# A change to a kernel

A Trainium2 kernel in raw Bass. Each change is traced through the code before it is run; then its result is given, and at the end why.

## The inputs

From the reference program:

~~~python
kernel_name = 'mk_xattn_ffn_d2_seqx_r8_c9b1b0'
~~~

The reference program's inputs, by name, type and shape:

~~~text
x: float32 [4, 512, 128]
ctx_768: float32 [4, 77, 96]
L0_xattn_Wq: float32 [128, 128]
L0_xattn_bq: float32 [128]
L0_xattn_Wk: float32 [96, 128]
L0_xattn_bk: float32 [128]
L0_xattn_Wv: float32 [96, 128]
L0_xattn_bv: float32 [128]
L0_xattn_Wo: float32 [128, 128]
L0_xattn_bo: float32 [128]
L0_ffn_Ws1: float32 [128, 64]
L0_ffn_Ws2: float32 [64, 128]
L0_ffn_W1: float32 [8, 128, 64]
L0_ffn_W2: float32 [8, 64, 128]
L0_ffn_Wr: float32 [128, 8]
L1_xattn_Wq: float32 [128, 128]
L1_xattn_bq: float32 [128]
L1_xattn_Wk: float32 [96, 128]
L1_xattn_bk: float32 [128]
L1_xattn_Wv: float32 [96, 128]
L1_xattn_bv: float32 [128]
L1_ffn_Ws: float32 [128, 8]
L1_ffn_bs: float32 [8]
L1_ffn_W1: float32 [8, 128, 512]
L1_ffn_b1: float32 [8, 512]
L1_ffn_W2: float32 [8, 512, 128]
L1_ffn_b2: float32 [8, 128]
~~~

## The kernel

This version passes the check below. Parts that the changes do not touch are left out, as marked.

~~~python
from contextlib import ExitStack
import numpy as np
import concourse.bass as bass
from concourse import mybir
F32 = mybir.dt.float32
BF16 = mybir.dt.bfloat16
F16 = mybir.dt.float16
I32 = mybir.dt.int32
U16 = mybir.dt.uint16
ALU = mybir.AluOpType
ACT = mybir.ActivationFunctionType
X = mybir.AxisListType.X
P = 128
B, T, D = 4, 512, 128
J = T // P
NT = B * J
NK, DC = 77, 96
H = 16
HD = D // H
HK = H * NK
G = 4
GH = H // G
GK = GH * NK
GC = -(-GK // P)
CW = -(-GK // GC)
CH = G * GC
WINDOW = max(c * CW % NK for c in range(GC)) + CW
GD = GH * HD
E, F = 8, 512
FC = F // P
CAP = B * T // E
SH = CAP // P
F0 = 64
EPS = 1e-5
CLAMP = 1e4
PART_MAX = 256.0
ROW = D + E
BITS = 30
HEAD_GROUPS = ((0, 6), (6, 6), (12, 4))
FAST, SLOTS = 2, CH
SKIP = 2
FIRST = float(np.array([((1 << FAST * SKIP) - 1) << (BITS - FAST * SKIP)], np.int32).view(np.float32)[0])
def chunk_rows(c):
    return min(CW, GK - c * CW)
def constants():
    r = np.arange(P)
# ... lines 47 to 56 left out
    before = (same & (r[:, None] % NT < r[None] % NT)).astype(np.float32)
# ... lines 58 to 68 left out
    cbits = np.broadcast_to(bits.reshape(1, -1), (P, bits.size))
    return {"c_f32": np.concatenate([c32, own, part_mask], 1).copy(), "c_bf16": c16, "c_neg": neg16, "c_rows": crow,
            "c_bits": np.ascontiguousarray(cbits)}
def program(nc, a, out):
    NSTEP = BITS // FAST
    K = 1 << FAST
    with ExitStack() as ctx:
        def sb(name, shape, dt=F32):
            return ctx.enter_context(nc.sbuf_tensor(name, shape, dt))
        def sem(name):
            return ctx.enter_context(nc.semaphore(name))
        gather_rows = nc.dram_tensor("gather_rows", (B * T, ROW), F32).ap()
        psum = ctx.enter_context(nc.psum_tensor("psum", [P, 8, 512], F32))
        bank = [psum[:, i, :] for i in range(8)]
        NV = GC * GD
# ... lines 84 to 92 left out
        ident16, prefix, before, ones16, same16 = (c16[:, i * P:(i + 1) * P] for i in range(5))
# ... lines 94 to 109 left out
        x = sb("x", [P, NT, D])
        res = sb("res", [P, NT, D])
        ctx_in = sb("ctx_in", [NK, B, DC])
        ctxT = sb("ctxT", [DC + 1, B, WINDOW])
# ... lines 114 to 120 left out
        k_stack = sb("k_stack", [P, B, G, GH, NK], F16)
        q_hi = sb("q_hi", [P, 2, T], F16)
        q_lo = sb("q_lo", [P, 2, T], F16)
        q_stack = sb("q_stack", [P, B, G, T], F16)
        v8 = sb("v8", [P, B, GC, G, GD])
        mrow = sb("mrow", [P, 2, J, H], BF16)
        mT = sb("mT", [P, 2, T], BF16)
        pT = sb("pT", [P, 2, CH, T])
        stats = sb("stats", [P, 4, J, 6])
        mv = sb("mv", [P, 4, J, 2])
        ve = sb("ve", [P, 4, J])
        rstd = sb("rstd", [P, 4, J])
        half_neg = sb("half_neg", [P, J])
        xn = sb("xn", [P, 3, J, D])
        xnT = sb("xnT", [P, 4, T])
        rden = sb("rden", [P, T])
        reach = sb("reach", [P, B])
        attT = sb("attT", [P, T])
        hid = sb("hid", [F0, T])
        hid2 = sb("hid2", [F0, T])
        top0 = sb("top0", [P, NT, E])
        q1T = sb("q1T", [P, T])
        p1 = sb("p1", [P, J, NK])
        m1 = sb("m1", [P, 2, J])
        den1 = sb("den1", [P, 2, J])
        r1 = sb("r1", [P, 2, J])
        p1T = sb("p1T", [NK, T])
        xrow = sb("xrow", [P, 2, J, ROW])
        lg = sb("lg", [P, 2, J, E])
        lm = sb("lm", [P, 2, J])
# ... lines 151 to 179 left out
        def logits(ps):
            return ps[:, 0:J * E].rearrange("p (j e) -> p j e", j=J)
        v_ps = prep_ps[0:CW, 0:GC * D]
        mT_ps = prep_ps[0:H, 0:256].bitcast(BF16)
# ... lines 184 to 190 left out
        out_base, out_add = sem("out_base"), sem("out_add")
        rows_out = [sem(f"rows_out{b}") for b in range(B)]
        got = [sem(f"got{e}") for e in range(E)]
        ones_set, ctxT_ps_done, ctxT_done = sem("ones_set"), sem("ctxT_ps_done"), sem("ctxT_done")
# ... lines 195 to 202 left out
        var_done = [sem(f"var_done{n}") for n in range(4)]
        rstd_done = [sem(f"rstd_done{n}") for n in range(4)]
        xn_done = [sem(f"xn_done{n}") for n in range(4)]
        xnT_ps_done = [sem(f"xnT_ps_done{n}") for n in range(4)]
        xnT_done = [sem(f"xnT_done{n}") for n in range(4)]
        q_ps_done = sem("q_ps_done")
# ... lines 209 to 219 left out
        chosen_done, chosenT_ps_done, pre_done, base_ps_done, cumx_done, idx_ps_done, idx_done = (
            sem(n) for n in ("chosen_done", "chosenT_ps_done", "pre_done", "base_ps_done", "cumx_done", "idx_ps_done", "idx_done"))
        xinT_ps_done, xinT_done, h_ps_done, gelu_done, y_ps_done, y_done = (
            sem(n) for n in ("xinT_ps_done", "xinT_done", "h_ps_done", "gelu_done", "y_ps_done", "y_done"))
        half_set, zeroed = sem("half_set"), sem("zeroed")
        suspect_done, flag_ps_done, flag_done, turn = sem("suspect_done"), sem("flag_ps_done"), sem("flag_done"), sem("turn")
        eq_done, rank_ps_done, ld_g = sem("eq_done"), sem("rank_ps_done"), sem("ld_g")
        dve_chain, pool_chain = sem("dve_chain"), sem("pool_chain")
        UNITS = B + 1
        halves = ((0, J // 2, (bank[2], bank[3]), bank[5]), (J // 2, J, (bank[0], bank[1]), bank[7]))
        def units(t):
            return [(t, 0, J, tail1_ps, tail2_ps)] if t < B - 1 else [(t + k, *half) for k, half in enumerate(halves)]
        def layer1_slot(t, s):
            if t == B - 2 and s >= 7:
                return s + 3
            return s if t < B - 1 else s - 2
        def router1_slot(t, s):
            return s + 3 if t == B - 2 else s
        def last_unit(t):
            return t + len(units(t))
        def tokens(dram, b):
            return dram[b].rearrange("(p j) d -> p j d", j=J)
        PREFIX = (("fetch", 4), ("rstd0", 2), ("norm0", 1), ("turn0", 1), ("turned0", 1), ("query", 1), ("queried", 1), ("score", 3))
        NAN = PREFIX + (("nan", 6),)
        TILE = PREFIX + (
# ... lines 245 to 254 left out
        LOADS = 32
        NAN_N, TILE_N = sum(n for _, n in NAN), sum(n for _, n in TILE)
        AFTER_NAN = LOADS + NT * NAN_N
        FLAGGED = 5
        TURNS_ALL = AFTER_NAN + FLAGGED + NT * TILE_N
        class Turns:
            def __init__(self, eng, stages, name, at):
                self.eng, self.at, self.k = eng, at + sum(n for _, n in stages[:[m for m, _ in stages].index(name)]), 0
            def __call__(self, held=True):
                self.eng.wait_ge(turn, self.at + self.k)
                if not held and self.eng is nc.vector:
                    self.eng.memset(idle[:, 0:1], 0.0)
                if not held and self.eng is nc.gpsimd:
                    self.eng.tensor_tensor(idle[:, 1:2], half_neg[:, 0:1], half_neg[:, 0:1], ALU.add)
                self.k += 1
            def end(self, ins):
                ins.then_inc(turn, 1)
# ... lines 272 to 274 left out
        for name, n in (("w", HK + CW), ("kbd", HK), ("wT", CH * P), ("x", D), ("n", D), ("nT", D), ("q", D), ("att", D), ("h", D),
                        ("v8", GC * D), ("v1", D), ("k1", NK + 1), ("row", ROW), ("stats", 6), ("mv", 2), ("ve", 1),
                        ("rstd", 1), ("m", H), ("den", H), ("lg", E), ("top", E), ("sel", E), ("a", E), ("b", E), ("one", 4)):
            spans[name] = arena0[:, at:at + n]
            at += n
# ... lines 280 to 302 left out
        def prefix_stages(eng, stages, at, i):
            if eng is nc.vector:
# ... lines 305 to 312 left out
                go(); go.end(eng.tensor_scalar(spans["q"], bank[1][:, 0:P], b_q[:, 0:1], None, ALU.add))
            if eng is nc.gpsimd:
                layer_rstd(eng, Turns(eng, stages, "rstd0", at))
            if eng is nc.tensor:
# ... lines 317 to 327 left out
        def layer_stats(eng, go):
            go(); go.end(eng.bn_stats(spans["stats"], spans["x"]))
            go(held=False); go.end(eng.bn_aggr(spans["mv"], spans["stats"]))
        def layer_rstd(eng, go):
            go(held=False); go.end(eng.tensor_scalar(spans["ve"], spans["mv"][:, 1:2], EPS, None, ALU.add))
            go(); go.end(eng.tensor_tensor(spans["rstd"], spans["ve"], half_neg[:, 0:1], ALU.pow))
        def normalised(eng, go, to):
            go(); go.end(eng.tensor_scalar(to, spans["x"], spans["mv"][:, 0:1], spans["rstd"], ALU.subtract, ALU.mult))
        def find_nan(eng, i):
            at = LOADS + i * NAN_N
            prefix_stages(eng, NAN, at, i)
            if eng is nc.vector:
                go = Turns(eng, NAN, "nan", at)
                w = spans["w"][:, 0:HK]
                for g, (h0, n) in enumerate(HEAD_GROUPS):
                    go(); go.end(eng.tensor_copy(w[:, h0 * NK:(h0 + n) * NK], bank[2 + g][:, 0:n * NK]))
                go(); go.end(eng.tensor_tensor(w, w, w, ALU.is_equal))
                go(); go.end(eng.tensor_reduce(spans["one"][:, 0:1], w, X, ALU.min))
                go(); go.end(eng.tensor_tensor(finite, finite, spans["one"][:, 0:1], ALU.min))
# ... lines 347 to 359 left out
        def run_tile(eng, i):
            at = AFTER_NAN + FLAGGED + i * TILE_N
            prefix_stages(eng, TILE, at, i)
            def stage(name):
                return Turns(eng, TILE, name, at)
# ... lines 365 to 432 left out
            if eng is nc.tensor:
# ... lines 434 to 440 left out
                for g in range(G):
                    for c in range(GC):
                        n, o = chunk_rows(c), c * D + g * GD
                        go(); go.end(eng.matmul(bank[0][:, g * GD:(g + 1) * GD], wT[0:n, c, g, :], spans["v8"][0:n, o:o + GD],
                                                start=(c == 0), stop=(c == GC - 1)))
                def turned(name, b, src, rows=P):
                    go = stage(name)
                    go(); go.end(eng.transpose(bank[b][0:rows, 0:P], src, ident))
                def product(name, to, lhsT, rhs):
                    go = stage(name)
                    go(); go.end(eng.matmul(to, lhsT, rhs, start=True, stop=True))
# ... lines 452 to 465 left out
            if eng is nc.scalar:
                def one(name, to, src, func=ACT.Copy, **more):
                    go = stage(name)
                    go(); go.end(eng.activation(to, src, func, **more))
# ... lines 470 to 479 left out
                one("turned2", spans["nT"], bank[0][:, 0:P])
                one("queried1", spans["q"], bank[1][:, 0:P], ACT.Identity, bias=b_q[:, 1:2])
                one("exp1", spans["w"][:, 0:NK], spans["w"][:, 0:NK], ACT.Exp)
                one("weights1_copy", spans["wT"][0:NK, 0:P], bank[1][0:NK, 0:P])
# ... lines 484 to 494 left out
        def _(sp):
# ... lines 496 to 516 left out
            def stack_queries(b):
                for r, (part, split) in enumerate(((q_hi, q_hi_done), (q_hi, q_hi_done), (q_lo, q_lo_done), (q_lo, q_lo_done))):
                    if r % 2 == 0:
                        sp.wait_ge(split, b)
                    for g in range(G):
                        sp.dma_start(q_stack[r * GD:(r + 1) * GD, b, g, :],
                                     part[g * GD:(g + 1) * GD, b % 2, :]).then_inc(q_stack_done[b], 16)
            stack_queries(1)
            for ph in range(B + 3):
# ... lines 526 to 532 left out
                if 0 <= b:
                    sp.wait_ge(prob_done, last_unit(b))
                    sp.dma_start(gather_rows[b * T:(b + 1) * T, :].rearrange("(p j) n -> p j n", j=J),
                                 xrow[:, b % 2, :, :]).then_inc(rows_out[b], 16)
                b = ph - 2
                if 0 <= b < B:
                    sp.wait_ge(res3_done, last_unit(b))
                    sp.dma_start(tokens(out, b), res[:, b * J:(b + 1) * J, :]).then_inc(out_base, 16)
            sp.wait_ge(out_base, 16 * B)
            sp.wait_ge(flag_done, 1)
# ... lines 543 to 548 left out
        def _(act):
# ... lines 550 to 554 left out
            def copy_T(n, u, ps, j0=0, j1=J):
                cols = slice(j0 * P, j1 * P)
                act.wait_ge(xnT_ps_done[n], u + 1)
                nc.scalar.copy(xnT[:, n, cols], ps[:, cols]).then_inc(xnT_done[n], 1)
            act.wait_ge(ctxT_ps_done, 1)
# ... lines 560 to 564 left out
            ins.then_inc(ctxT_done, 1)
            copy_T(0, 0, prep_ps)
            for u in range(2):
                act.wait_ge(k4_ps_done, u + 1)
                nc.scalar.activation(k_parts[:, 2 * u:2 * u + 2].rearrange("p g b k -> p g (b k)"), k4_ps[:, 2 * u:2 * u + 2, :], ACT.Copy,
                                     scale=float(HD) ** -0.5).then_inc(k_hi_done, 1)
            act.wait_ge(b_q4_done, 1)
            for u in range(2):
                act.wait_ge(q4_ps_done, u + 1)
                for g in (2 * u, 2 * u + 1):
                    ins = nc.scalar.activation(q_stack[:, 0, g, :], q4_ps[:, g, :], ACT.Identity, bias=b_q4[:, g:g + 1])
                ins.then_inc(q4_hi_done, 1)
            def q_high(b):
                act.wait_ge(q_ps_done, b)
                if b >= 3:
                    act.wait_ge(q_stack_done[b - 2], 256)
                nc.scalar.activation(q_hi[:, b % 2, :], prep_ps[:, :], ACT.Identity, bias=b_q[:, 0:1]).then_inc(q_hi_done, 1)
            copy_T(0, 1, prep_ps)
            q_high(1)
            for ph in range(B + 3):
                b = ph
                for s in range(SLOTS):
                    if b < B:
                        act.wait_ge(st_ps_done, b * CH + s + 1)
                        if b >= 2 and s == 0:
                            act.wait_ge(o_ps_done, b - 1)
                        n = chunk_rows(s // G)
                        nc.scalar.activation(pT[0:n, b % 2, s, :], ST_ps[s % 2][0:n, :], ACT.Exp).then_inc(exp_done, 1)
                    if b + 2 < B and s == 1:
                        copy_T(0, b + 2, prep_ps)
                    if b + 2 < B and s == 2:
                        q_high(b + 2)
                    if b == 0 and s == 3:
                        act.wait_ge(k1_ps_done, 1)
                        nc.scalar.copy(k1T[:].rearrange("p b k -> p (b k)"), tail2_ps[:, 0:B * NK]).then_inc(k1_done, 1)
                    if b == 0 and s == 5:
                        act.wait_ge(v1_ps_done, 1)
                        nc.scalar.copy(v1[:].rearrange("p b k -> p (b k)"), tail2_ps[0:NK, :]).then_inc(v1_done, 1)
                    if b == 0 and s == 7:
                        act.wait_ge(kT_ps_done, 1)
                        nc.scalar.activation(kT[:].rearrange("p b k -> p (b k)"), tail2_ps[:, 0:B * NK], ACT.Copy,
                                             scale=float(HD) ** -0.5).then_inc(kT_done, 1)
                    if b == 0 and s == 9:
                        act.wait_ge(b1_ps_done, 1)
                        nc.scalar.copy(b1[:], tail2_ps[:, 0:E * FC]).then_inc(b1_done, 1)
                    t = ph - 1
                    for u, j0, j1, ps, _ in units(t) if 0 <= t < B else ():
                        cols = slice(j0 * P, j1 * P)
                        if s == 7:
# ... lines 614 to 619 left out
                    t = ph - 2
                    for u, j0, j1, _, ps in units(t) if 0 <= t < B else ():
                        cols = slice(j0 * P, j1 * P)
                        if s == layer1_slot(t, 2):
                            copy_T(2, u, ps, j0, j1)
                        if s == layer1_slot(t, 3):
                            act.wait_ge(q1_ps_done, u + 1)
                            nc.scalar.activation(q1T[:, cols], ps[:, cols], ACT.Identity, bias=b_q[:, 1:2]).then_inc(q1_done, 1)
                        if s == layer1_slot(t, 5):
                            act.wait_ge(sub1_done, u + 1)
# ... lines 630 to 633 left out
                    t = ph - 3
                    for u, j0, j1, _, ps in units(t) if 0 <= t < B else ():
                        if s == router1_slot(t, 0):
                            copy_T(3, u, ps, j0, j1)
# ... lines 638 to 640 left out
            def experts(again):
                for e in range(E):
                    n = again * E + e
                    act.wait_ge(xinT_ps_done, n + 1)
                    nc.scalar.copy(xinT[:, e % 2, :], bank[e % 2][:, 0:CAP]).then_inc(xinT_done, 1)
                    if n >= 2:
                        act.wait_ge(y_ps_done, n - 1)
                    for c in range(FC):
                        act.wait_ge(h_ps_done, n * FC + c + 1)
                        nc.scalar.activation(hg[:, e % 2, c, :], bank[2 + c][:, 0:CAP], ACT.Gelu_apprx_tanh,
                                             bias=b1[:, e * FC + c:e * FC + c + 1]).then_inc(gelu_done, 1)
            act.wait_ge(b1_done, 1)
            experts(0)
# ... lines 654 to 661 left out
        def _(pe):
            def transposes(n, b, ps, j0=0, j1=J):
                src = xrow[:, b % 2, :, 0:D] if n == 3 else xn[:, n]
                for j in range(j0, j1):
                    ins = pe.transpose(ps[:, j * P:(j + 1) * P], src[:, j, :], ident)
                ins.then_inc(xnT_ps_done[n], 1)
            def prep_T(b):
                pe.wait_ge(xn_done[0], b + 1)
                if b == 1:
                    pe.wait_ge(q4_lo_done, 2)
                if b >= 2:
                    pe.wait_ge(mT_done, b - 1)
                if b >= 3:
                    pe.wait_ge(v8_done, b - 2)
                transposes(0, b, prep_ps)
            def prep_q(b):
                pe.wait_ge(xnT_done[0], b + 1)
                pe.matmul(prep_ps[:, :], w_q[:, 0, :], xnT[:, 0, :], start=True, stop=True).then_inc(q_ps_done, 1)
            def scores(b, j, groups=range(G)):
                if j == 0 and groups[0] == 0:
                    if b == 0:
                        pe.wait_ge(q4_lo_done, 2)
                    else:
                        pe.wait_ge(q_stack_done[b], 256)
                    pe.wait_ge(k_stack_done, b + 1)
# ... lines 687 to 692 left out
            def maxima_T(b, j):
                pe.wait_ge(max_done, G * (b * J + j + 1))
                if j == 0:
                    if b == 0:
                        pe.wait_ge(q_lo_done, 1)
                    pe.wait_ge(v8_done, b)
                ins = pe.transpose(mT_ps[:, j * P:(j + 1) * P], mrow[:, b % 2, j, :], ident16)
                if j == J - 1:
                    ins.then_inc(mT_ps_done, 1)
            def values(b):
                for c in range(GC):
                    o = c * CW % NK
                    ins = pe.matmul(v_ps[:, c * D:(c + 1) * D], ctxT[:, b, o:o + CW], w_kv[:, 1, :], start=True, stop=True)
                ins.then_inc(v_ps_done, 1)
            def scores_T(b, s):
                if s == 0:
                    pe.wait_ge(mT_done, b + 1)
                if b * CH + s >= 2:
                    pe.wait_ge(exp_done, b * CH + s - 1)
                c, g = s // G, s % G
                n, o = chunk_rows(c), c * CW
                pe.matmul(ST_ps[s % 2][0:n, :], k_stack[:, b, g].rearrange("p h k -> p (h k)")[:, o:o + n], q_stack[:, b, g, :],
                          start=True, stop=False)
                pe.matmul(ST_ps[s % 2][0:n, :], neg_head[:, g * GK + o:g * GK + o + n], mT[:, b % 2, :], start=False,
                          stop=True).then_inc(st_ps_done, 1)
# ... lines 718 to 762 left out
            for ph in range(B + 3):
                b = ph
                for s in range(SLOTS):
# ... lines 766 to 800 left out
                    for u, j0, j1, ps, _ in units(t) if 0 <= t < B else ():
# ... lines 802 to 810 left out
                        if s == 7:
                            pe.wait_ge(xn_done[1], u + 1)
                            transposes(1, t, ps[0], j0, j1)
                        if s == 8:
# ... lines 815 to 832 left out
                    for u, j0, j1, _, ps in units(t) if 0 <= t < B else ():
                        cols = slice(j0 * P, j1 * P)
                        if s == layer1_slot(t, 2):
                            pe.wait_ge(xn_done[2], u + 1)
                            if t == 0:
                                pe.wait_ge(b1_done, 1)
# ... lines 839 to 861 left out
                    t = ph - 3
                    for u, j0, j1, _, ps in units(t) if 0 <= t < B else ():
                        if s == router1_slot(t, 0):
                            pe.wait_ge(xn_done[3], u + 1)
                            transposes(3, t, ps, j0, j1)
                        if s == router1_slot(t, 1):
# ... lines 868 to 871 left out
            def threshold(again):
                pe.transpose(bank[7][:, 0:P], prob[:].rearrange("p e t -> p (e t)"), ident).then_inc(probT_ps_done, 1)
                for i in range(0 if again else SKIP, NSTEP):
                    pe.wait_ge(ge_done, i - SKIP + 1 + again * NSTEP)
                    pe.matmul(bank[6][:, 0:K], same16, count16[:], start=True, stop=True).then_inc(cnt_ps_done, 1)
            def indices(again):
                pe.wait_ge(pre_done, again + 1)
                pe.matmul(bank[6][:, 0:1], before, pre[:, P - 1:P], start=True, stop=True)
                pe.matmul(bank[6][:, 1:2], same16, pre[:, P - 1:P], start=True, stop=True).then_inc(base_ps_done, 1)
                for g in range(2):
                    pe.wait_ge(cumx_done, 2 * again + g + 1)
                    for h in range(SH):
                        oh = onehot[:, h * P:(h + 1) * P]
                        if g == 0:
                            pe.matmul(bank[4 + h][:, 0:E], oh, tile_rows[:], start=True, stop=True)
                        pe.matmul(bank[2 * h + g][:, :], oh, cumx[:, 4 * g:4 * g + 4, :].rearrange("p e t -> p (e t)"), start=True,
                                  stop=True).then_inc(idx_ps_done, 1)
            def rows_T(again, e):
                n = again * E + e
                pe.wait_ge(got[e], 16 * SH * (again + 1))
                if e >= 2:
                    pe.wait_ge(xinT_done, n - 1)
                else:
                    pe.wait_ge(idx_done, 2 * again + 2)
                for h in range(SH):
                    ins = pe.transpose(bank[e % 2][:, h * P:(h + 1) * P], xin[:, e, h, 0:D], ident)
                ins.then_inc(xinT_ps_done, 1)
# ... lines 899 to 941 left out
                pe.matmul(bank[7][:, E * B:E * B + E], ones16, gtb[:], start=True, stop=True).then_inc(rank_ps_done, 1)
                pe.wait_ge(chosen_done, 1)
                pe.transpose(bank[6][:, 0:P // 2].bitcast(BF16), chosen[:].rearrange("p e t -> p (e t)"), ident16).then_inc(chosenT_ps_done, 1)
                indices(1)
                experts(1)
        @block.vector
        def _(dve):
            count = [0]
            def settle(ins):
                count[0] += 1
                ins.then_inc(dve_chain, 1)
                dve.wait_ge(dve_chain, count[0])
            def ln_stats(n, src, j0=0, j1=J):
                for j in range(j0, j1):
                    ins = dve.bn_stats(stats[:, n, j, :], src[:, j, :])
                settle(ins)
                for j in range(j0, j1):
                    ins = dve.bn_aggr(mv[:, n, j, :], stats[:, n, j, :])
                ins.then_inc(var_done[n], 1)
            def ln_apply(n, u, src, dst, j0=0, j1=J):
                dve.wait_ge(rstd_done[n], u + 1)
                for j in range(j0, j1):
                    ins = dve.tensor_scalar(dst[:, j, :], src[:, j, :], mv[:, n, j, 0:1], rstd[:, n, j:j + 1],
                                            ALU.subtract, ALU.mult)
                ins.then_inc(xn_done[n], 1)
            def rtiles(b):
                return res[:, b * J:(b + 1) * J, :]
            def ln0(b):
                ln0_stats(b)
                ln0_apply(b)
            def add_attention1(t):
                for u, j0, j1, _, ps in units(t):
                    dve.wait_ge(o1_ps_done, u + 1)
                    dve.wait_ge(r1_done, u + 1)
                    for j in range(j0, j1):
                        ins = dve.scalar_tensor_tensor(res[:, t * J + j, :], ps[:, j * P:(j + 1) * P],
                                                       r1[:, t % 2, j:j + 1], res[:, t * J + j, :], ALU.mult, ALU.add)
                    ins.then_inc(res3_done, 1)
                    dve.wait_ge(res3_done, u + 1)
                    ln_stats(3, rtiles(t), j0, j1)
            def ln3_apply(t):
                if t >= 2:
                    dve.wait_ge(rows_out[t - 2], 16)
                for u, j0, j1, _, _ in units(t):
                    ln_apply(3, u, rtiles(t), xrow[:, t % 2, :, 0:D], j0, j1)
            def ln0_stats(b):
                dve.wait_ge(ld_x[b], 16)
                ln_stats(0, x[:, b * J:(b + 1) * J, :])
            def ln0_apply(b):
                src = x[:, b * J:(b + 1) * J, :]
                if b >= 1:
                    dve.wait_ge(xnT_ps_done[0], b)
                ln_apply(0, b, src, xn[:, 0])
            def q_low(b):
                dve.wait_ge(q_hi_done, b)
                if b >= 3:
                    dve.wait_ge(q_stack_done[b - 2], 256)
                dve.scalar_tensor_tensor(q_lo[:, b % 2, :], prep_ps[:, :], b_q[:, 0:1], q_hi[:, b % 2, :], ALU.add,
                                         ALU.subtract).then_inc(q_lo_done, 1)
            def maxima(b, j, groups=range(G)):
                for g in groups:
                    u = (b * J + j) * G + g
                    dve.wait_ge(s_ps_done, u + 1)
                    dve.tensor_reduce(mrow[:, b % 2, j, g * GH:(g + 1) * GH], S_ps[u % 2][:, 0:GK].rearrange("p (h k) -> p h k", h=GH),
                                      X, ALU.max).then_inc(max_done, 1)
            def maxima_out(b):
                dve.wait_ge(mT_ps_done, b + 1)
                dve.tensor_copy(mT[0:H, b % 2, :], mT_ps).then_inc(mT_done, 1)
                dve.tensor_reduce(reach[:, b:b + 1], mrow[:, b % 2].rearrange("p j h -> p (j h)"), X, ALU.max,
                                  apply_absolute_value=True)
            def values_out(b):
                dve.wait_ge(v_ps_done, b + 1)
                for c in range(GC):
                    ins = dve.tensor_tensor(v8[0:CW, b, c], v_ps[:, c * D:(c + 1) * D].rearrange("p (g d) -> p g d", g=G),
                                            value_mask[0:CW, c, :].unsqueeze(1).broadcast_to([CW, G, GD]), ALU.mult)
                ins.then_inc(v8_done, 1)
            def normalise(b):
                dve.wait_ge(o_ps_done, b + 1)
                for _, j0, j1, _, _ in units(b):
                    cols = slice(j0 * P, j1 * P)
                    settle(dve.reciprocal(rden[:, cols], den_ps[:, cols]))
                    dve.tensor_tensor(attT[:, cols], O_ps[:, cols], rden[:, cols], ALU.mult).then_inc(attT_done, 1)
            with nc.allow_low_precision("a shift of the exponent that numerator and denominator share"):
                dve.memset(half_neg[:], -0.5).then_inc(half_set, 1)
                dve.memset(ctxT[DC:DC + 1, :, :], 1.0).then_inc(ones_set, 1)
                dve.memset(mT[:], 0.0)
                dve.memset(neg_head[:], 0.0).then_inc(zeroed, 1)
                ln0(0)
                ln0_stats(1)
                dve.wait_ge(ld_bq, 16)
                for g in range(G):
                    for r in range(4):
                        ins = dve.tensor_copy(b_q4[r * GD:(r + 1) * GD, g:g + 1], b_q[g * GD:(g + 1) * GD, 0:1])
                ins.then_inc(b_q4_done, 1)
                ln0_apply(1)
                for u in range(2):
                    dve.wait_ge(k_hi_done, u + 1)
                    for r in (1, 3):
                        part = k_parts[r * GD:(r + 1) * GD, 2 * u:2 * u + 2].rearrange("p g b k -> p g (b k)")
                        ins = dve.scalar_tensor_tensor(part, k4_ps[r * GD:(r + 1) * GD, 2 * u:2 * u + 2, :], float(HD) ** -0.5, part,
                                                       ALU.mult, ALU.subtract)
                    ins.then_inc(k_lo_done, 1)
                for u in range(2):
                    dve.wait_ge(q4_hi_done, u + 1)
                    for g in (2 * u, 2 * u + 1):
                        part = q_stack[2 * GD:, 0, g, :]
                        ins = dve.scalar_tensor_tensor(part, q4_ps[2 * GD:, g, :], b_q4[2 * GD:, g:g + 1], part, ALU.add, ALU.subtract)
                    ins.then_inc(q4_lo_done, 1)
                dve.wait_ge(ld_c32, 16)
                maxima(0, 0)
                ln0_stats(2)
                maxima(0, 1)
                q_low(1)
                maxima(0, 2)
                ln0_apply(2)
                maxima(0, 3)
                for ph in range(B + 3):
                    b = ph
                    for s in range(SLOTS):
                        if b < B and s == 0:
                            maxima_out(b)
                        if b + 1 < B and s >= 4:
                            maxima(b + 1, (s - 4) // 2, range((s % 2) * 2, (s % 2) * 2 + 2))
                        if b + 2 < B and s == 2:
                            q_low(b + 2)
                        if b < B and s == 4:
                            values_out(b)
                        if b + 3 < B and s == 7:
                            ln0_stats(b + 3)
                        if b + 3 < B and s == 10:
                            ln0_apply(b + 3)
                        t = ph - 2
                        for u, j0, j1, _, _ in units(t) if 0 <= t < B and s == 0 else ():
                            ln_apply(2, u, rtiles(t), xn[:, 2], j0, j1)
                        if ph == B + 1 and s == 0:
                            add_attention1(B - 2)
                            ln3_apply(B - 2)
                        t = ph - 3
                        for u, j0, j1, _, ps in units(t) if 0 <= t < B else ():
                            js = slice(j0, j1)
                            l, m = lg[:, t % 2, js], lm[:, t % 2, js]
                            m_rows = m.unsqueeze(2).broadcast_to([P, j1 - j0, E])
                            if s == router1_slot(t, 1):
                                dve.wait_ge(lg1_ps_done, u + 1)
                                settle(dve.tensor_tensor(l, logits(ps)[:, js], bs_rows[:].unsqueeze(1).broadcast_to([P, j1 - j0, E]), ALU.add))
                                settle(dve.tensor_reduce(m, l, X, ALU.max))
                                dve.tensor_tensor(l, l, m_rows, ALU.subtract).then_inc(sub2_done, 1)
                            if s == router1_slot(t, 3):
                                dve.wait_ge(exp2_done, u + 1)
                                settle(dve.tensor_reduce(m, l, X, ALU.add))
                                settle(dve.reciprocal(m, m))
                                settle(dve.tensor_tensor(xrow[:, t % 2, js, D:ROW], l, m_rows, ALU.mult))
                                dve.tensor_copy(prob[:, :, t * J + j0:t * J + j1].rearrange("p e j -> p j e"),
                                                xrow[:, t % 2, js, D:ROW]).then_inc(prob_done, 1)
                        t = ph - 2
                        for u, j0, j1, _, ps in units(t) if 0 <= t < B else ():
                            js = slice(j0, j1)
                            if s == layer1_slot(t, 5):
                                dve.wait_ge(s1_ps_done, u + 1)
                                sc = ps[:, 0:J * NK].rearrange("p (j k) -> p j k", j=J)[:, js]
                                settle(dve.tensor_reduce(m1[:, t % 2, js], sc, X, ALU.max))
                                dve.tensor_tensor(p1[:, js], sc, m1[:, t % 2, js].unsqueeze(2).broadcast_to([P, j1 - j0, NK]),
                                                  ALU.subtract).then_inc(sub1_done, 1)
                            if s == layer1_slot(t, 7):
                                dve.wait_ge(exp1_done, u + 1)
                                settle(dve.tensor_reduce(den1[:, t % 2, js], p1[:, js], X, ALU.add))
                                dve.reciprocal(r1[:, t % 2, js], den1[:, t % 2, js]).then_inc(r1_done, 1)
                        t = ph - 1
                        if 0 <= t < B and s == 3:
                            normalise(t)
                        for u, j0, j1, ps, _ in units(t) if 0 <= t < B else ():
                            added = ps[1][:, :].rearrange("p (j d) -> p j d", j=J)[:, j0:j1]
                            stream = rtiles(t)[:, j0:j1]
                            if s == 5:
                                dve.wait_ge(wo_ps_done, u + 1)
                                dve.wait_ge(res0_done, t + 1)
                                settle(dve.tensor_tensor(stream, added, stream, ALU.add))
                                ln_stats(1, rtiles(t), j0, j1)
                            if s == 6:
                                ln_apply(1, u, rtiles(t), xn[:, 1], j0, j1)
                            if s == (9 if t < B - 1 else 11):
                                dve.wait_ge(lg0_ps_done, u + 1)
                                for j in range(j0, j1):
                                    ins = dve.max(top0[:, t * J + j, :], logits(ps[0])[:, j, :])
                                ins.then_inc(top0_done, 1)
                            if s == 10:
                                dve.wait_ge(ffn_ps_done, u + 1)
                                dve.tensor_tensor(stream, added, stream, ALU.add).then_inc(res2_done, 1)
                                dve.wait_ge(res2_done, u + 1)
                                ln_stats(2, rtiles(t), j0, j1)
                        t = ph - 2
                        if 0 <= t < B and t != B - 2 and s == layer1_slot(t, 8):
                            add_attention1(t)
                        if 0 <= t < B and t != B - 2 and s == 10:
                            ln3_apply(t)
                def threshold(again):
                    bits = bit_steps[:].rearrange("p (i k) -> p i k", k=K)
                    dve.memset(count16[:], float(CAP))
                    settle(dve.memset(follow[:], 0.0 if again else FIRST))
                    first = 0 if again else SKIP
                    dve.tensor_tensor(cand[:].bitcast(I32), follow[:, 0, :].bitcast(I32), bits[:, first, :], ALU.bitwise_or)
                    dve.wait_ge(probT_ps_done, again + 1)
                    settle(dve.tensor_copy(probT[:], bank[7][:, 0:P]))
                    for i in range(first, NSTEP):
                        for k in range(1, K):
                            ins = dve.tensor_scalar(passing[:, k, :], probT[:], cand[:, k:k + 1], None, ALU.is_ge, ALU.add,
                                                    accum_out=count16[:, k:k + 1])
                        ins.then_inc(ge_done, 1)
                        settle(dve.tensor_tensor(follow[:].bitcast(I32), cand[:].bitcast(I32).unsqueeze(2).broadcast_to([P, K, K]),
                                                 bits[:, i + 1, :].unsqueeze(1).broadcast_to([P, K, K]), ALU.bitwise_or))
                        dve.wait_ge(cnt_ps_done, i - SKIP + 1 + again * NSTEP)
                        settle(dve.scalar_tensor_tensor(survivors[:], bank[6][:, 0:K].unsqueeze(2).broadcast_to([P, K, K]), CAP - 0.5,
                                                        follow[:], ALU.is_ge, ALU.mult))
                        settle(dve.tensor_reduce(cand[:], survivors[:].rearrange("p j k -> p k j"), X, ALU.max))
# ... lines 1156 to 1180 left out
                def experts(again):
                    for e in range(E):
                        dve.wait_ge(y_ps_done, again * E + e + 1)
                        settle(dve.tensor_tensor(y[:, e], bank[6 + e % 2][:, 0:CAP].rearrange("p (h d) -> p h d", h=SH),
                                                 b2_rows[:, e, :].unsqueeze(1).broadcast_to([P, SH, D]), ALU.add))
                        dve.tensor_tensor(y[:, e], y[:, e], xin[:, e, :, D + e].unsqueeze(2).broadcast_to([P, SH, D]),
                                          ALU.mult).then_inc(y_done, 1)
# ... lines 1188 to 1194 left out
                def any_false(ok, column):
                    settle(dve.tensor_reduce(suspect[:, column:column + 1], ok, X, ALU.min))
                    settle(dve.tensor_scalar(suspect[:, column:column + 1], suspect[:, column:column + 1], -1.0, 1.0, ALU.mult, ALU.add))
# ... lines 1198 to 1218 left out
                with dve.If(dve.value_load(flag[0:1, 0:1], min_val=0, max_val=1) > 0):
# ... lines 1220 to 1254 left out
                    indices(1)
                    experts(1)
        @block.gpsimd
        def _(pool):
            count = [0]
            def settle(ins):
                count[0] += 1
                ins.then_inc(pool_chain, 1)
                pool.wait_ge(pool_chain, count[0])
            def ln_rstd(n, u, j0=0, j1=J):
                js = slice(j0, j1)
                pool.wait_ge(var_done[n], u + 1)
                settle(nc.gpsimd.tensor_scalar(ve[:, n, js], mv[:, n, js, 1], EPS, None, ALU.add))
                nc.gpsimd.tensor_tensor(rstd[:, n, js], ve[:, n, js], half_neg[:, js], ALU.pow).then_inc(rstd_done[n], 1)
            def ln_rstds(n, t):
                for u, j0, j1, _, _ in units(t) if 0 <= t < B else ():
                    ln_rstd(n, u, j0, j1)
            def stack_keys(b):
                nc.gpsimd.tensor_tensor(k_stack[:, b], k_parts[:, :, b, :].unsqueeze(2).broadcast_to([P, G, GH, NK]),
                                        part_mask.unsqueeze(1).unsqueeze(3).broadcast_to([P, G, GH, NK]), ALU.mult).then_inc(k_stack_done, 1)
            def residual(b):
                nc.gpsimd.tensor_tensor(res[:, b * J:(b + 1) * J, :], x[:, b * J:(b + 1) * J, :],
                                        bo_rows[:].unsqueeze(1).broadcast_to([P, J, D]), ALU.add).then_inc(res0_done, 1)
            pool.wait_ge(ld_k, 32)
            nc.gpsimd.tensor_copy(w_k4[:], w_kv[:, 0, :].rearrange("p (g d) -> p g d", g=G).unsqueeze(2).broadcast_to([DC + 1, G, 4, GD])
                                  ).then_inc(w_k4_done, 1)
            pool.wait_ge(half_set, 1)
            ln_rstd(0, 0)
            pool.wait_ge(ld_q0, 16)
            nc.gpsimd.tensor_copy(w_q4[:], w_q[:, 0, :].rearrange("p (g d) -> p g d", g=G).unsqueeze(2).broadcast_to([P, G, 4, GD])
                                  ).then_inc(w_q4_done, 1)
            ln_rstd(0, 1)
            pool.wait_ge(k_lo_done, 2)
            pool.wait_ge(ld_c32, 16)
            stack_keys(0)
            for n, (w, bias) in enumerate((("L0_xattn_Wv", "L0_xattn_bv"), ("L1_xattn_Wk", "L1_xattn_bk"), ("L1_xattn_Wv", "L1_xattn_bv"))):
                pool.dma_start(w_kv[0:DC, n + 1, :], a[w]).then_inc(ld_kv, 16)
                pool.dma_start(w_kv[DC:DC + 1, n + 1, :], a[bias].rearrange("(o d) -> o d", o=1)).then_inc(ld_kv, 16)
            ln_rstd(0, 2)
            stack_keys(1)
            pool.wait_ge(ld_bo, 16)
            residual(0)
            for ph in range(B + 2):
# ... lines 1298 to 1304 left out
                if ph == B:
                    ln_rstds(2, ph - 1)
                    ln_rstds(3, ph - 2)
                else:
                    ln_rstds(3, ph - 2)
                    ln_rstds(2, ph - 1)
            flat = out.rearrange("b t d -> (b t) d")
            def experts(again):
                for e in range(E):
                    pool.wait_ge(idx_done, 2 * again + e // 4 + 1)
                    for h in range(SH):
                        nc.gpsimd.indirect_dma_start(xin[:, e, h, :], None, gather_rows, bass.IndirectOffsetOnAxis(idx[:, h, e:e + 1], 0),
                                                     bounds_check=B * T - 1, oob_is_err=False).then_inc(got[e], 16)
                for e in range(E):
                    n = again * E + e
                    pool.wait_ge(y_done, n + 1)
                    if n >= 1:
                        pool.wait_ge(out_add, 16 * SH * n)
                    for h in range(SH):
                        nc.gpsimd.indirect_dma_start(flat, bass.IndirectOffsetOnAxis(idx[:, h, e:e + 1], 0), y[:, e, h, :], None,
                                                     bounds_check=B * T - 1, oob_is_err=True, compute_op=ALU.add).then_inc(out_add, 16)
                pool.wait_ge(out_add, 16 * SH * E * (again + 1))
            for b in range(B):
                pool.wait_ge(rows_out[b], 16)
            pool.wait_ge(out_base, 16 * B)
            pool.wait_ge(o_ps_done, B)
            experts(0)
            pool.wait_ge(flag_done, 1)
            with pool.If(pool.value_load(flag[0:1, 0:1], min_val=0, max_val=1) > 0):
                start_general(pool)
                with pool.Fori(0, NT) as i:
                    find_nan(pool, i)
                with pool.Fori(0, NT) as i:
                    run_tile(pool, i)
                experts(1)
_INS = ["x", "ctx_768", "L0_xattn_Wq", "L0_xattn_bq", "L0_xattn_Wk", "L0_xattn_bk", "L0_xattn_Wv", "L0_xattn_bv",
# ... lines 1341 to 1343 left out
def kernel(**inputs):
    import concourse.bacc as bacc
    from concourse.bass_utils import run_bass_kernel_spmd
    nc = bacc.Bacc("TRN2", target_bir_lowering=False, num_devices=1)
    arrays, args = {}, {}
    for name, v in [(n, np.ascontiguousarray(inputs[n])) for n in _INS] + list(constants().items()):
        arrays[f"in_{name}"] = v
        args[name] = nc.dram_tensor(f"in_{name}", v.shape, mybir.dt.from_np(v.dtype), kind="ExternalInput").ap()
    out = nc.dram_tensor("out_0", (B, T, D), F32, kind="ExternalOutput").ap()
    program(nc, args, out)
    r = run_bass_kernel_spmd(nc, [arrays], core_ids=[0])
    return r.results[0]["out_0"]
~~~

## The check

Each version is built for the chip and then run in the instruction-level simulator with its race detector on. The run must end, and the outputs must be finite and agree with the reference within bounds. A version can fail by a data race, a semaphore race, a deadlock, NaN or inf, wrong values, a read of memory that it has not written, or a refusal by the build. The simulator fills memory that was never written with NaN and refuses most reads of bytes that still belong to an earlier tile. The race detector takes semaphore waits and drains, with what follows from them, as order. Queue order serves between TensorE's matmuls and transposes, except in the row-tile case below; on another engine it does not order a compute instruction's write after an earlier compute instruction's read, whatever the distance. It also counts as data races, when nothing orders them, two engines on one PSUM bank and 32-partition quadrant, reads included; two matmuls from different row tiles of one tiling mode into one bank and quadrant; and two Pool instructions in which different Q7 cores both read or both write the same 16 partitions, the cores being counted from each operand's start partition. A wait on an engine's compute instruction covers its earlier compute instructions. Most reads of SBUF or PSUM bytes last written under another tensor's name are refused, padding included.

## Change 1, to the kernel above

~~~diff
--- before.py
+++ after.py
@@ -130,6 +130,7 @@
         mv = sb("mv", [P, 4, J, 2])
         ve = sb("ve", [P, 4, J])
         rstd = sb("rstd", [P, 4, J])
+        shift = sb("shift", [P, 4, J])
         half_neg = sb("half_neg", [P, J])
         xn = sb("xn", [P, 3, J, D])
         xnT = sb("xnT", [P, 4, T])
@@ -229,6 +230,8 @@
         halves = ((0, J // 2, (bank[2], bank[3]), bank[5]), (J // 2, J, (bank[0], bank[1]), bank[7]))
         def units(t):
             return [(t, 0, J, tail1_ps, tail2_ps)] if t < B - 1 else [(t + k, *half) for k, half in enumerate(halves)]
+        def scalar_applies(n, t):
+            return 1 <= t if n == 0 else n >= 2 and t < B - 1
         def layer1_slot(t, s):
             if t == B - 2 and s >= 7:
                 return s + 3
@@ -574,12 +577,21 @@
                 for g in (2 * u, 2 * u + 1):
                     ins = nc.scalar.activation(q_stack[:, 0, g, :], q4_ps[:, g, :], ACT.Identity, bias=b_q4[:, g:g + 1])
                 ins.then_inc(q4_hi_done, 1)
+            def ln_apply(n, t, src, dst):
+                act.wait_ge(rstd_done[n], t + 1)
+                for j in range(J):
+                    ins = nc.scalar.activation(dst[:, j, :], src[:, j, :], ACT.Identity, bias=shift[:, n, j:j + 1], scale=rstd[:, n, j:j + 1])
+                ins.then_inc(xn_done[n], 1)
+            def rtiles(b):
+                return res[:, b * J:(b + 1) * J, :]
             def q_high(b):
                 act.wait_ge(q_ps_done, b)
                 if b >= 3:
                     act.wait_ge(q_stack_done[b - 2], 256)
                 nc.scalar.activation(q_hi[:, b % 2, :], prep_ps[:, :], ACT.Identity, bias=b_q[:, 0:1]).then_inc(q_hi_done, 1)
+            ln_apply(0, 1, x[:, J:2 * J], xn[:, 0])
             copy_T(0, 1, prep_ps)
+            ln_apply(0, 2, x[:, 2 * J:3 * J], xn[:, 0])
             q_high(1)
             for ph in range(B + 3):
                 b = ph
@@ -590,6 +602,16 @@
                             act.wait_ge(o_ps_done, b - 1)
                         n = chunk_rows(s // G)
                         nc.scalar.activation(pT[0:n, b % 2, s, :], ST_ps[s % 2][0:n, :], ACT.Exp).then_inc(exp_done, 1)
+                    if b + 3 < B and s == 10:
+                        ln_apply(0, b + 3, x[:, (b + 3) * J:(b + 4) * J], xn[:, 0])
+                    t = ph - 2
+                    if 0 <= t < B - 1 and s == 1:
+                        ln_apply(2, t, rtiles(t), xn[:, 2])
+                    t = ph - 3
+                    if 0 <= t < B - 1 and s == 0:
+                        if t >= 2:
+                            act.wait_ge(rows_out[t - 2], 16)
+                        ln_apply(3, t, rtiles(t), xrow[:, t % 2, :, 0:D])
                     if b + 2 < B and s == 1:
                         copy_T(0, b + 2, prep_ps)
                     if b + 2 < B and s == 2:
@@ -951,7 +973,9 @@
                 count[0] += 1
                 ins.then_inc(dve_chain, 1)
                 dve.wait_ge(dve_chain, count[0])
-            def ln_stats(n, src, j0=0, j1=J):
+            def ln_stats(n, u, src, j0=0, j1=J):
+                if u >= 1:
+                    dve.wait_ge(rstd_done[n], u)
                 for j in range(j0, j1):
                     ins = dve.bn_stats(stats[:, n, j, :], src[:, j, :])
                 settle(ins)
@@ -978,7 +1002,7 @@
                                                        r1[:, t % 2, j:j + 1], res[:, t * J + j, :], ALU.mult, ALU.add)
                     ins.then_inc(res3_done, 1)
                     dve.wait_ge(res3_done, u + 1)
-                    ln_stats(3, rtiles(t), j0, j1)
+                    ln_stats(3, u, rtiles(t), j0, j1)
             def ln3_apply(t):
                 if t >= 2:
                     dve.wait_ge(rows_out[t - 2], 16)
@@ -986,11 +1010,9 @@
                     ln_apply(3, u, rtiles(t), xrow[:, t % 2, :, 0:D], j0, j1)
             def ln0_stats(b):
                 dve.wait_ge(ld_x[b], 16)
-                ln_stats(0, x[:, b * J:(b + 1) * J, :])
+                ln_stats(0, b, x[:, b * J:(b + 1) * J, :])
             def ln0_apply(b):
                 src = x[:, b * J:(b + 1) * J, :]
-                if b >= 1:
-                    dve.wait_ge(xnT_ps_done[0], b)
                 ln_apply(0, b, src, xn[:, 0])
             def q_low(b):
                 dve.wait_ge(q_hi_done, b)
@@ -1033,7 +1055,6 @@
                     for r in range(4):
                         ins = dve.tensor_copy(b_q4[r * GD:(r + 1) * GD, g:g + 1], b_q[g * GD:(g + 1) * GD, 0:1])
                 ins.then_inc(b_q4_done, 1)
-                ln0_apply(1)
                 for u in range(2):
                     dve.wait_ge(k_hi_done, u + 1)
                     for r in (1, 3):
@@ -1053,7 +1074,6 @@
                 maxima(0, 1)
                 q_low(1)
                 maxima(0, 2)
-                ln0_apply(2)
                 maxima(0, 3)
                 for ph in range(B + 3):
                     b = ph
@@ -1068,14 +1088,11 @@
                             values_out(b)
                         if b + 3 < B and s == 7:
                             ln0_stats(b + 3)
-                        if b + 3 < B and s == 10:
-                            ln0_apply(b + 3)
                         t = ph - 2
-                        for u, j0, j1, _, _ in units(t) if 0 <= t < B and s == 0 else ():
+                        for u, j0, j1, _, _ in units(t) if 0 <= t < B and s == 0 and not scalar_applies(2, t) else ():
                             ln_apply(2, u, rtiles(t), xn[:, 2], j0, j1)
                         if ph == B + 1 and s == 0:
                             add_attention1(B - 2)
-                            ln3_apply(B - 2)
                         t = ph - 3
                         for u, j0, j1, _, ps in units(t) if 0 <= t < B else ():
                             js = slice(j0, j1)
@@ -1116,7 +1133,7 @@
                                 dve.wait_ge(wo_ps_done, u + 1)
                                 dve.wait_ge(res0_done, t + 1)
                                 settle(dve.tensor_tensor(stream, added, stream, ALU.add))
-                                ln_stats(1, rtiles(t), j0, j1)
+                                ln_stats(1, u, rtiles(t), j0, j1)
                             if s == 6:
                                 ln_apply(1, u, rtiles(t), xn[:, 1], j0, j1)
                             if s == (9 if t < B - 1 else 11):
@@ -1128,11 +1145,11 @@
                                 dve.wait_ge(ffn_ps_done, u + 1)
                                 dve.tensor_tensor(stream, added, stream, ALU.add).then_inc(res2_done, 1)
                                 dve.wait_ge(res2_done, u + 1)
-                                ln_stats(2, rtiles(t), j0, j1)
+                                ln_stats(2, u, rtiles(t), j0, j1)
                         t = ph - 2
                         if 0 <= t < B and t != B - 2 and s == layer1_slot(t, 8):
                             add_attention1(t)
-                        if 0 <= t < B and t != B - 2 and s == 10:
+                        if 0 <= t < B and s == 10 and not scalar_applies(3, t):
                             ln3_apply(t)
                 def threshold(again):
                     bits = bit_steps[:].rearrange("p (i k) -> p i k", k=K)
@@ -1264,8 +1281,16 @@
             def ln_rstd(n, u, j0=0, j1=J):
                 js = slice(j0, j1)
                 pool.wait_ge(var_done[n], u + 1)
+                if u >= 1:
+                    pool.wait_ge(xn_done[n], u)
+                if scalar_applies(n, u):
+                    nc.gpsimd.tensor_scalar(shift[:, n, js], mv[:, n, js, 0], -1.0, None, ALU.mult)
                 settle(nc.gpsimd.tensor_scalar(ve[:, n, js], mv[:, n, js, 1], EPS, None, ALU.add))
-                nc.gpsimd.tensor_tensor(rstd[:, n, js], ve[:, n, js], half_neg[:, js], ALU.pow).then_inc(rstd_done[n], 1)
+                ins = nc.gpsimd.tensor_tensor(rstd[:, n, js], ve[:, n, js], half_neg[:, js], ALU.pow)
+                if scalar_applies(n, u):
+                    settle(ins)
+                    ins = nc.gpsimd.tensor_tensor(shift[:, n, js], shift[:, n, js], rstd[:, n, js], ALU.mult)
+                ins.then_inc(rstd_done[n], 1)
             def ln_rstds(n, t):
                 for u, j0, j1, _, _ in units(t) if 0 <= t < B else ():
                     ln_rstd(n, u, j0, j1)
~~~

### Trace

1. The hunks in order.
- `shift` [P,4,J] F32 is added, 64 bytes per partition.
- `scalar_applies(n, t)` is true for n=0 with t≥1, and for n≥2 with t<3.
- ACT gains `ln_apply` and `rtiles`, with calls for (0,1) and (0,2) before the loop.
- In ACT's loop come (0,3) at ph0 s10, (2,t) at s1 and (3,t) at s0, the last with a `rows_out` wait.
- DVE `ln_stats` takes `u` and waits `rstd_done[n] >= u`.
- DVE drops `ln0_apply(1..3)` with their `xnT_ps_done[0]` waits, `ln_apply(2,t<3)` and `ln3_apply(t<3)`.
- Pool `ln_rstd` waits `xn_done[n] >= u` and computes `shift`.

2. Operands. ACT computes func(scale*in+bias), and the Trainium skill's "ScalarE: Activation LUTs" allows scale and bias as per-partition pointers. `rstd[:, n, j:j+1]` and `shift[:, n, j:j+1]` are [128,1] fp32 in SBUF. The value is x·rstd − mean·rstd, which equals (x−mean)·rstd up to rounding. Pool's `mv[:, n, js, 0]` matches `shift[:, n, js]` in shape, and both are in SBUF. All start at partition 0, so Q7 cores keep to their own partitions.

3. Is `shift` written before it is read? Pool writes −mean, then `ve`, whose `settle` covers both. The pow is settled too, then `shift*rstd` carries `rstd_done`. ACT asks for (0,1..3), (2,0..2) and (3,0..2). `scalar_applies` is evaluated with u, and u=t for t<3; for n=0 the calls use u=b. The sets agree. Units 3 and 4 of n=2,3 are false and remain with DVE.

4. Can Pool overwrite `rstd` or `shift` while unit u−1 reads them? `pool.wait_ge(xn_done[n], u)` needs the previous apply complete, whichever engine did it. `ve` is ordered through the same wait. In the other direction, DVE's `bn_stats` and `bn_aggr` overwrite `stats` and `mv`. `rstd_done[n] >= u` covers Pool's reads of `mv` and, through `var_done`, DVE's earlier aggregation reads. DVE's own apply reads of `mv` are covered by the `settle` before `bn_aggr`.

5. xn[:,0]. The dropped `xnT_ps_done[0] >= b` has to come from elsewhere. ACT's (0,1) follows `copy_T(0, 0, prep_ps)`, which waited for 1. Its (0,2) follows `copy_T(0,1)`, which waited for 2. At ph0 s10, (0,3) follows `copy_T(0,2)` at s1, which waited for 3. Every overwrite follows the transpose that read the old data. `x` reaches ACT through `ld_x`, DVE, `var_done`, Pool and `rstd_done`.

6. Did PE use `xn_done[0]` from DVE as cover for prep_ps reads? `prep_T(2)` also waits `mT_done >= 1`, issued after `q_low(1)`, which itself waited `q_hi_done`. `prep_T(3)` waits `mT_done >= 2`, after `q_low(2)`, and `v8_done >= 1`. The reads remain covered. For `prep_T(1)`, the increment now comes from ACT after its q4 work, a later point than before.

7. Start-up cycle? DVE: `ln0(0)` needs `rstd_done[0]` 1, then `ln0_stats(1)` waits for the same value. Pool's (0,1) needs var 2 and xn 1, giving rstd 2. ACT (0,1) makes xn 2, and PE transposes for `copy_T(0,1)`. ACT (0,2) now stands before `q_high(1)` and wants rstd 3. That needs `ln0_stats(2)`, after `maxima(0, 0)` only; DVE waits on q_hi later, in `q_low(1)`. `scores(0,0)` prints waits on `q4_lo_done` and `k_stack_done >= 1`; Pool's `stack_keys(0)` follows (0,1). No cycle. The PE start-up order and part of scores are left out, but DVE's printed order already required scores(0,0) before `q_low(1)`.

8. Middle trip, ph=3. ACT s0 runs exp, then (3,0), with rstd_done[3]≥1 from Pool ph2, fed by DVE ph2 s8. PE `transposes(3, 0)` is at the end of slot 0. ACT s1 runs (2,1) with rstd_done[2]≥2 from Pool ph2, fed by DVE ph2 s10. PE needs it at s2. DVE s10 `ln_stats(2,2)` waits rstd_done[2]≥2, which is already posted. Pool then does (3,1), with xn_done[3]≥1 from ACT s0, and (2,2), with xn_done[2]≥2 from ACT s1.

9. The halves, ph=4. At s5 DVE runs unit 3, then `ln_stats(1,4)` waits rstd_done[1]≥4 inside the unit loop. Pool's unit 3 needs var 4 and xn_done[1]≥3, from ph3 s6, so it proceeds. Its unit 4 wants xn_done[1]≥4, given by DVE's first apply at s6, and DVE's second apply then gets rstd 5. Pool's lines calling n=1 are left out. At s10 `ln_stats(2,4)` waits rstd_done[2]≥4; the `ph == B` arm puts n=2 first, and ACT (2,2) at ph4 s1 gives xn 3. Pool's unit 4 waits for xn 4 from DVE ph5 s0, where unit 3 is applied before unit 4. This closes.

10. ph=5. After those applies DVE runs `add_attention1(2)`; its stats wait rstd_done[3]≥2 from ph3. Pool (3,2) follows, then ACT (3,2) at s0. ACT holds `copy_T(2,3)` behind this, so could DVE need it first? DVE s0 uses o1_ps_done≥3 and r1_done≥3, both products of ph4 slots. No. PE wants xn_done[3]≥3 at slot 3. `add_attention1(3)` at s6 waits rstd_done[3]≥3, then ≥4 for its second half; Pool's unit 3 has xn 3 from ACT. `ln3_apply(3)` at s10 gives xn 4 and releases Pool's unit 4.

11. Are increments of one `xn_done` by two engines unordered? n=0: DVE posts 1, Pool waits for it before rstd 2, then ACT posts 2. n=2 and n=3: DVE's fourth needs rstd 4, which needs xn 3 from ACT. All increments are chained.

12. xrow. The removed DVE `rows_out[t - 2]` wait also protected DVE's write of columns D:ROW. For t=2 ACT waits `rows_out[0]` before applying; DVE's write waits `exp2_done >= 3`, which ACT posts later in its stream. Covered. The older PE transpose was awaited by ACT's `copy_T(3,0)`. SP's row DMA waits `prob_done`, downstream of `exp2_done`, so ACT's columns have landed.

13. res and xn[:,2]. ACT reads `res` for (2,t); DVE's later write waits `o1_ps_done`, which lies behind PE's wait on xn_done[2]. xn[:,2] for t≥1 follows ACT's `copy_T(2,t-1)`. DVE's t=3 write follows its `s1_ps_done >= 3` wait. DVE's self-overwrite of `mrow` after `reach` keeps settles between, such as `ln0_stats(3)` at ph0 s7.

14. Weighing. No fault found. The riskiest new access is DVE's write of xrow columns D:ROW for t=2 without its own `rows_out[0]` wait, closed by `dve.wait_ge(exp2_done, u + 1)`. Residual doubt is the unprinted PE and Pool order. The forecast is a pass.

Verdict before the run: it passes the check (chance of passing: 86 in 100).

### Result

The version passed the check.

## Why change 1 passed

A near version failed with a data race:

~~~text
RaceCondition: Single-core race (core 0)
WRITE(shift) without proper synchronization with prior op READ(shift) which is Activation instruction #16, but this WRITE is only synchronized with Activation instructions through #15.
Prior Instruction I-256 : ACT Activation wait:S[rstd_done0]>=2 out=[dt.float32@xn_set:[[1536, 128], [1, 128]]] in=[dt.float32@x_set+512:[[2048, 128], [1, 128]], dt.float32@shift_set:[[16, 128], [1, 1]], dt.float32@rstd_set:[[16, 128], [1, 1]], 0] func=ActivationFunctionType.Identity 
[cut]
~~~

From that version to this one:

~~~diff
--- before.py
+++ after.py
@@ -974,5 +974,7 @@
                 ins.then_inc(dve_chain, 1)
                 dve.wait_ge(dve_chain, count[0])
-            def ln_stats(n, src, j0=0, j1=J):
+            def ln_stats(n, u, src, j0=0, j1=J):
+                if u >= 1:
+                    dve.wait_ge(rstd_done[n], u)
                 for j in range(j0, j1):
                     ins = dve.bn_stats(stats[:, n, j, :], src[:, j, :])
@@ -1001,5 +1003,5 @@
                     ins.then_inc(res3_done, 1)
                     dve.wait_ge(res3_done, u + 1)
-                    ln_stats(3, rtiles(t), j0, j1)
+                    ln_stats(3, u, rtiles(t), j0, j1)
             def ln3_apply(t):
                 if t >= 2:
@@ -1009,5 +1011,5 @@
             def ln0_stats(b):
                 dve.wait_ge(ld_x[b], 16)
-                ln_stats(0, x[:, b * J:(b + 1) * J, :])
+                ln_stats(0, b, x[:, b * J:(b + 1) * J, :])
             def ln0_apply(b):
                 src = x[:, b * J:(b + 1) * J, :]
@@ -1132,5 +1134,5 @@
                                 dve.wait_ge(res0_done, t + 1)
                                 settle(dve.tensor_tensor(stream, added, stream, ALU.add))
-                                ln_stats(1, rtiles(t), j0, j1)
+                                ln_stats(1, u, rtiles(t), j0, j1)
                             if s == 6:
                                 ln_apply(1, u, rtiles(t), xn[:, 1], j0, j1)
@@ -1144,5 +1146,5 @@
                                 dve.tensor_tensor(stream, added, stream, ALU.add).then_inc(res2_done, 1)
                                 dve.wait_ge(res2_done, u + 1)
-                                ln_stats(2, rtiles(t), j0, j1)
+                                ln_stats(2, u, rtiles(t), j0, j1)
                         t = ph - 2
                         if 0 <= t < B and t != B - 2 and s == layer1_slot(t, 8):
@@ -1280,4 +1282,6 @@
                 js = slice(j0, j1)
                 pool.wait_ge(var_done[n], u + 1)
+                if u >= 1:
+                    pool.wait_ge(xn_done[n], u)
                 if scalar_applies(n, u):
                     nc.gpsimd.tensor_scalar(shift[:, n, js], mv[:, n, js, 0], -1.0, None, ALU.mult)
~~~

`shift` and `rstd` have one slot per layer norm `n`, reused for every tile. After the change, ACT reads them in `ln_apply` and Pool rewrites them in `ln_rstd`. Pool's `pool.wait_ge(xn_done[n], u)` keeps this right: before it writes for unit u, the apply of unit u-1 must have posted. A wait on the last of its four activations covers the earlier ones.

The near version lacks that wait. The message names ACT I-256, which waits `rstd_done0>=2` and reads `x_set+512`. That is `ln_apply(0, 1, ...)` with j=0, since J·D = 512. The WRITE(shift) is not identified. It is likely Pool's `tensor_scalar` for (0,2), which `var_done[0] >= 3` does not order after ACT #16. The rule comes from the check and the message.

In the kernel before the change there was no `shift`. DVE itself read `rstd` and then ran the next `ln_stats`, whose `settle` covered those reads before `var_done` released Pool.

The other added wait, `dve.wait_ge(rstd_done[n], u)`, keeps `bn_aggr` off `mv` while Pool reads it. DVE's own apply used to give that order. A race there without the wait is not shown.

On a chip. No chip run of this version is shown, and a pass in the simulator leaves that open.

The trace in hindsight. Step 4 decided it: it asks whether Pool can overwrite `rstd` or `shift` and closes with `pool.wait_ge(xn_done[n], u)`, the line the near version lacks. It also gives the right reason for the `rstd_done` wait in `ln_stats`. Steps 9 to 11 recount correctly, including xn_done[2] at 3 before rstd 4. Step 14 ranks the xrow write as riskiest, while the near run failed on `shift`. Steps 7, 9, 10 and 12 lean partly on left-out PE, Pool or ACT lines, step 12 on ACT's `exp2_done` increment. The pass settles start-up, the split-unit order and the xrow cover in the simulator only.

To carry over. When an apply step moves to another engine, check each reused statistics buffer in both directions: the engine that rewrites it must be ordered after the new reader's reads, by waits or drains with what follows from them (here a wait on the new reader), and the old reader's wait may have ordered other writes too.
